# A change to a kernel

A Trainium2 kernel in raw Bass for eight cores. Each change is traced through the code before it is run; then its result is given, and at the end why.

## The inputs

From the reference program:

~~~python
kernel_name = 'mk_conv_preact_d4_conv_nhwc256_r4_4f69e1'
~~~

The reference program's inputs, by name, type and shape, before any split over the cores:

~~~text
x: float32 [2, 64, 64, 64]
L0_conv_kernel: float32 [3, 3, 2, 32, 64]
L0_conv_bias: float32 [64]
L1_conv_W: float32 [64, 64]
L2_conv_W: float32 [64, 64]
L3_conv_W_in: float32 [256, 64]
L3_conv_conv_w: float32 [128, 1, 4]
L3_conv_conv_b: float32 [128]
L3_conv_W_out: float32 [64, 128]
~~~

## The kernel

This version passes the check below. Parts that the changes do not touch are left out, as marked.

~~~python
from contextlib import ExitStack
import concourse.bass as bass
from concourse import mybir
F32 = mybir.dt.float32
F16 = mybir.dt.float16
U32 = mybir.dt.uint32
ALU = mybir.AluOpType
ACT = mybir.ActivationFunctionType
CORES = 8
B, IMG, C = 2, 64, 64
SHARES = CORES // B
T = IMG * IMG
HALVES = 2
HC = HALVES * C
HT = T // HALVES
HROWS = IMG // HALVES
QT = T // SHARES
SEAMS = SHARES
CTX = C // 2
LAYERS = 2
BANK = 512
CHUNKS = HT // BANK
TILES = T // 128
HTILES = HT // 128
DI = 128
TAPS = 4
GN_EPS = 1e-5
SIM_EPS = 1e-12
XN_SCALE = 256.0
P_SCALE = 2.0 ** 14
RELU_SCALE = P_SCALE ** 0.5 / XN_SCALE ** 2
T_SCALE = 16.0
EXPONENT = 0x7F800000
STEP_TILES = 4
STEPS = TILES // STEP_TILES
GROUPS = T // BANK
LSTEPS = GROUPS * STEPS
PCOLS = STEP_TILES * BANK
AHEAD = 4
R_SLOTS, P_SLOTS, H_SLOTS = 4, 4, 4
PAIRS = (0, 2, 6)
LAST_WHOLE = 4
FIRST_DVE_SQUARES = (0, 1, 3)
VALUE_STEPS = (2, 4)
def is_whole(step):
    return step < STEPS or step % (STEPS // HALVES) == STEPS // HALVES - 1 or step >= LSTEPS - LAST_WHOLE
def squared_by_dve(step):
    group, p = divmod(step, STEPS)
    if group == 0:
        return step in FIRST_DVE_SQUARES + (STEPS - 1,)
    return is_whole(step) and step < LSTEPS - LAST_WHOLE and (p == STEPS - 1 or group % 2 == 1)
def steps_done(kind, layer, step, others=False):
    return sum((kind(i) != others) * (layer + (i <= step)) for i in range(LSTEPS))
NORMED = (3, 2, 0, 1)
VALUES_ORDER = (3, 2, 0, 1)
SQUARED_BY_ACT = (slice(0, BANK), slice(BANK, 2 * BANK), slice(2 * BANK, 2 * BANK + BANK // 2))
SQUARED_BY_DVE = (slice(3 * BANK, HT), slice(2 * BANK + BANK // 2, 3 * BANK))
LOW_AHEAD_OF_POOL = 2
SPREAD_BANKS = (4, 5)
VBATCH = 4
VALUE_BATCHES = HTILES // VBATCH
ROWS = BANK // IMG
LEAD = TAPS
STRIP_ROWS = HROWS + 2
TAP_ROWS = {0: 0, 2: CTX, 1: 2 * CTX}
CENTRE_ROW = 3 * CTX
NORM_PACK = 4
LAST_ROW = (HTILES // NORM_PACK - 1) * HALVES
CONST_WIDTHS = (128, HC, 128, LAST_ROW + 32, SEAMS)
START_WARM = 13
WARM_PRODUCTS = ((0, 8), (10, 3), (6, 8), (10, 12))
OWN = 4
PIECE = QT // OWN
def half_of(h):
    return slice(h * C, (h + 1) * C)
def chunk(n):
    return slice(n * BANK, (n + 1) * BANK)
def own_piece(n):
    return slice(n * PIECE, (n + 1) * PIECE)
def strip_part(n):
    return 0 if n == 0 else n * ROWS + 2, (n + 1) * ROWS + 2
STRIP_INNER = slice(1, IMG - 1)
STRIP_EDGES = (
    (slice(TAP_ROWS[0], TAP_ROWS[0] + CTX), slice(IMG - 1, IMG)),
    (slice(TAP_ROWS[2], TAP_ROWS[2] + CTX), slice(0, 1)),
    (slice(TAP_ROWS[1], CENTRE_ROW + CTX), slice(0, IMG, IMG - 1)),
)
class Chain:
    def __init__(self, eng, sem):
        self.eng, self.sem, self.n = eng, sem, 0
    def link(self, ins):
        self.n += 1
        ins.then_inc(self.sem, 1)
        self.eng.wait_ge(self.sem, self.n)
def build(nc, x, x_strips, constants, conv_k, conv_b, w1, w2, w_in, dw_w, dw_b, w_out, out):
    with ExitStack() as ctx:
        def sb(name, shape, dt=F32):
            return ctx.enter_context(nc.sbuf_tensor(name, shape, dt))
        def sem(name):
            return ctx.enter_context(nc.semaphore(name))
        X = sb("X", [HC, HT])
        Xn = sb("Xn", [HC, HT])
        Hn, Hsq = sb("Hn", [HC, HT]), sb("Hsq", [HC, HT])
        XS = sb("XS", [128, T], F16)
        XR = sb("XR", [128, T], F16)
        TS = sb("TS", [128, HALVES, HTILES, 2 * C], F16)
# ... lines 107 to 118 left out
        y_unscale = sb("y_unscale", [HC, LAYERS])
        w_in_nat = sb("w_in_nat", [DI, 2, C])
        w_out_nat = sb("w_out_nat", [C, DI])
        dw = sb("dw", [DI, TAPS])
        dw_bias = sb("dw_bias", [DI, 1])
        w_taps_nat = sb("w_taps_nat", [DI, TAPS, C])
        w_taps = sb("w_taps", [128, 2, DI])
        gate_abs = sb("gate_abs", [DI, C])
        gate_max = sb("gate_max", [DI, 1])
        gate_pow = sb("gate_pow", [DI, 1])
        gate_inv = sb("gate_inv", [DI, 1])
        gate_unscale = sb("gate_unscale", [DI, 1])
        gate_nat = sb("gate_nat", [DI, C])
        gate_t = sb("gate_t", [C, DI])
        gate_hi = sb("gate_hi", [2 * C, DI], F16)
        gate_lo = sb("gate_lo", [2 * C, DI], F16)
        w_outT = sb("w_outT", [DI, C])
        bn = sb("bn", [HC, CHUNKS, 6])
        mv = sb("mv", [HC, 2])
        gmean = sb("gmean", [HC, 1])
        dev2 = sb("dev2", [HC, 1])
        eps, unread = sb("eps", [HC, 1]), sb("unread", [HC, 1])
        gvar = sb("gvar", [HC, 1])
        gstd = sb("gstd", [HC, 1])
        rstd0 = sb("rstd0", [HC, 1])
        newton = sb("newton", [HC, 1])
        rhalf = sb("rhalf", [HC, 1])
        mhalf = sb("mhalf", [HC, 1])
        rstd = sb("rstd", [HC, 1])
        nshift = sb("nshift", [HC, 1])
        row_of = sb("row_of", [128, HTILES, HC])
        n2, nrm, nrt, inv = (sb(n, [128, 128]) for n in ("n2", "nrm", "nrt", "inv"))
        TW = sb("TW", [128, HALVES, HTILES, C])
        Rr = [sb(f"R{i}", [128, PCOLS])[:] for i in range(R_SLOTS)]
        Pp = [sb(f"P{i}", [128, PCOLS])[:] for i in range(P_SLOTS)]
# ... lines 154 to 158 left out
        before = sb("before", [HC, TAPS - 1])
# ... lines 160 to 163 left out
        PS = ctx.enter_context(nc.psum_tensor("PS", [128, 8, BANK], F32))
        def value_sums(v):
            return PS[:, v, :].rearrange("p (k h d) -> p h k d", h=HALVES, d=C)
# ... lines 167 to 172 left out
        dve_step, epi_step = sem("dve_step"), sem("epi_step")
        wsq_ready, wnorm_ready, wstd_in, wstd_ready, wscaled_ready = (
            sem(n) for n in ("wsq_ready", "wnorm_ready", "wstd_in", "wstd_ready", "wscaled_ready"))
        wgate_ready, gate_lo_ready = sem("wgate_ready"), sem("gate_lo_ready")
        wtaps_ready, wtapsT_ready, w_last_ready = sem("wtaps_ready"), sem("wtapsT_ready"), sem("w_last_ready")
        stats_ready, gmean_ready, dev2_ready, gvar_ready, std_ready, norm_ready = (
            sem(n) for n in ("stats_ready", "gmean_ready", "dev2_ready", "gvar_ready", "std_ready", "norm_ready"))
        strip_dve_ready, strip_act_ready, conv_ready, x_updated = (
            sem(n) for n in ("strip_dve_ready", "strip_act_ready", "conv_ready", "x_updated"))
        h_ready, hsq_ready, hsq_dve_ready, n2_ready, n2max_ready, nrm_ready, inv_ready = (
            sem(n) for n in ("h_ready", "hsq_ready", "hsq_dve_ready", "n2_ready", "n2max_ready", "nrm_ready", "inv_ready"))
        bc_ready, xn_ready = sem("bc_ready"), sem("xn_ready")
        hi_ready = [sem(f"hi{h}_ready") for h in range(HALVES)]
        lo_ready = [sem(f"lo{h}_ready") for h in range(HALVES)]
        first_hi_crossed, first_lo_crossed = sem("first_hi_crossed"), sem("first_lo_crossed")
        keys_moved = [sem(f"keys{i}_moved") for i in range(CHUNKS)]
        queries_moved = [None] + [sem(f"queries{i}_moved") for i in range(1, GROUPS)]
        t_ready, thi_ready, tlo_ready = sem("t_ready"), sem("thi_ready"), sem("tlo_ready")
        s_ready, relu_done, sq_done, whole_ready, ph_done, pl_ready, pv_done, y_used, tw_ready = (
            sem(n) for n in ("s_ready", "relu_done", "sq_done", "whole_ready", "ph_done", "pl_ready", "pv_done", "y_used",
                             "tw_ready"))
        def wait_squared(eng, layer, step):
            if squared_by_dve(step):
                eng.wait_ge(whole_ready, steps_done(squared_by_dve, layer, step))
            else:
                eng.wait_ge(sq_done, steps_done(squared_by_dve, layer, step, others=True))
        def wait_split(eng, layer, step):
            eng.wait_ge(pl_ready, steps_done(is_whole, layer, step, others=True))
        def wait_weights_used(eng, layer, step):
            if is_whole(step):
                eng.wait_ge(pv_done, layer * LSTEPS + step + 1)
            else:
                wait_split(eng, layer, step)
        before_normed, before_ready, seq_first_ready, seq_second_ready, h_hi_ready, h_lo_ready = (
# ... lines 207 to 210 left out
        ZEROS = 5
        CONV_LOADS = 7
        block = ctx.enter_context(nc.Block())
        @block.sync
        def _(sp):
            for n in range(CHUNKS):
                sp.dma_start(X[:, chunk(n)], x[n]).then_inc(x_loaded[n], 16)
            sp.dma_start(consts[:], constants).then_inc(consts_loaded, 16)
            for n in range(CHUNKS):
                first, end = strip_part(n)
                sp.dma_start(strips[:, :, first:end, :], x_strips[:, :, first:end, :]).then_inc(strip_loaded[n], 16)
                if n == 0:
                    for kx in (0, 2):
# ... lines 224 to 229 left out
                    for h in range(HALVES):
                        sp.dma_start(conv_bias[half_of(h), :], conv_b.rearrange("(f o) -> f o", o=1)).then_inc(
                            conv_w_loaded, 16)
                if n == 1:
                    for l, w in enumerate((w1, w2)):
                        for h in range(HALVES):
                            sp.dma_start(w_diag[half_of(h), l, half_of(h)], w).then_inc(sim_w_loaded, 16)
            sp.dma_start(w_in_nat[:], w_in.rearrange("(s d) c -> d s c", s=2)).then_inc(ssm_w_loaded, 16)
            sp.dma_start(dw[:], dw_w.rearrange("d o k -> d (o k)")).then_inc(ssm_w_loaded, 16)
            sp.dma_start(dw_bias[:], dw_b.rearrange("(d o) -> d o", o=1)).then_inc(ssm_w_loaded, 16)
            sp.dma_start(w_out_nat[:], w_out).then_inc(ssm_w_loaded, 16)
            for layer in range(LAYERS):
                for i in range(CHUNKS):
                    own, cols = chunk(i), chunk(CHUNKS + i)
                    sp.wait_ge(hi_ready[1], layer * CHUNKS + i + 1)
                    sp.dma_start(XS[0:C, cols], XR[C:HC, cols]).then_inc(keys_moved[i], 16)
                    if i >= 1:
                        sp.wait_ge(lo_ready[0], layer * CHUNKS + i + 1)
                        sp.dma_start(XR[C:HC, own], XS[0:C, own]).then_inc(queries_moved[i], 16)
                        sp.dma_start(XR[0:C, own], XS[C:HC, own]).then_inc(queries_moved[i], 16)
                    sp.wait_ge(lo_ready[1], layer * CHUNKS + i + 1)
                    sp.dma_start(XR[0:C, cols], XS[C:HC, cols]).then_inc(queries_moved[CHUNKS + i], 16)
            for n in range(OWN):
                sp.wait_ge(x_final, n + 1)
# ... lines 254 to 256 left out
        def _(pool):
# ... lines 258 to 268 left out
            for side, ky in enumerate((0, 2)):
                for k in range(SEAMS):
                    nc.gpsimd.tensor_tensor(conv_seam[:, side, k, :], conv_w[:, ky, :],
                                            mask[:, k:k + 1].to_broadcast([128, C]), ALU.mult).then_inc(seam_w_ready, 1)
            pool.wait_ge(sim_w_loaded, 16 * LAYERS * HALVES)
            nc.gpsimd.tensor_tensor(w_sq[:], w_diag[:], w_diag[:], ALU.mult).then_inc(wsq_ready, 1)
            rows = half_of(1)
            for layer in range(LAYERS):
# ... lines 277 to 295 left out
        def _(act):
            def group_std(done):
                act.wait_ge(gmean_ready, done)
                nc.scalar.activation(dev2[:], PS[:, 6, 0:1], ACT.Square, bias=mv[:, 0:1], scale=-1.0).then_inc(dev2_ready, 1)
                act.wait_ge(gvar_ready, done)
                nc.scalar.activation(gstd[:], PS[:, 4, 0:1], ACT.Sqrt, bias=eps[:]).then_inc(std_ready, 1)
# ... lines 302 to 305 left out
            for n in range(CHUNKS):
                act.wait_ge(strip_loaded[n], 16)
                first, end = strip_part(n)
                part = strip[1][:, first:end, STRIP_INNER]
                nc.scalar.activation(part, part, ACT.Identity, bias=nshift[:], scale=rstd[:]).then_inc(strip_act_ready, 1)
            act.wait_ge(wstd_in, 1)
            nc.scalar.activation(w_pow[:], w_pow[:], ACT.Sqrt).then_inc(wstd_ready, 1)
            for layer in range(LAYERS):
# ... lines 314 to 325 left out
                for n, v in enumerate(VALUES_ORDER):
# ... lines 327 to 329 left out
                    act.wait_ge(t_ready, layer * VALUE_BATCHES + n + 1)
                    nc.scalar.activation(TW[:, :, v * VBATCH:(v + 1) * VBATCH, :], value_sums(v), ACT.Copy).then_inc(
                        tw_ready, 1)
                def high_part(i):
                    act.wait_ge(xn_ready, layer * CHUNKS + i + 1)
                    cols = chunk(i)
                    nc.scalar.activation(XS[0:C, cols], Xn[0:C, cols], ACT.Copy).then_inc(hi_ready[0], 1)
                    if i == 0:
                        nc.scalar.activation(XR[C:HC, cols], Xn[0:C, cols], ACT.Copy).then_inc(first_hi_crossed, 1)
                def relu(step, parts=range(2)):
                    at = layer * LSTEPS + step
                    if at >= R_SLOTS:
                        wait_squared(act, *divmod(at - R_SLOTS, LSTEPS))
                    for e in parts:
                        bank = PAIRS[(step * 2 + e) % len(PAIRS)]
                        act.wait_ge(s_ready, at * 2 + e + 1)
                        nc.scalar.activation(Rr[step % R_SLOTS][:, e * 2 * BANK:(e + 1) * 2 * BANK],
                                             PS[:, bank:bank + 2, :].rearrange("p z n -> p (z n)"),
                                             ACT.Relu, scale=RELU_SCALE).then_inc(relu_done, 1)
                def square(step):
                    at = layer * LSTEPS + step
                    act.wait_ge(relu_done, at * 2 + 2)
                    if at >= P_SLOTS:
                        wait_weights_used(act, *divmod(at - P_SLOTS, LSTEPS))
                    nc.scalar.activation(Pp[step % P_SLOTS], Rr[step % R_SLOTS], ACT.Square).then_inc(sq_done, 1)
                for i in range(CHUNKS - 1):
                    high_part(i)
# ... lines 357 to 373 left out
                nc.scalar.activation(Su[n], PS[:, n, 0:PIECE], ACT.Silu, bias=dw_bias[:, 0:1])
                nc.scalar.activation(Sz[n], PS[:, n, PIECE:2 * PIECE], ACT.Silu, scale=gate_unscale[:, 0:1]).then_inc(
                    silu_done, 1)
        @block.vector
        def _(dve):
            link = Chain(dve, dve_step).link
            for h in range(HALVES):
                nc.vector.memset(w_diag[half_of(h), :, half_of(1 - h)], 0.0).then_inc(zeros_ready, 1)
            nc.vector.memset(conv_w[TAP_ROWS[1]:TAP_ROWS[1] + CTX, 1, :], 0.0).then_inc(zeros_ready, 1)
            nc.vector.memset(conv_w[CENTRE_ROW:, 0:3:2, :], 0.0).then_inc(zeros_ready, 1)
            nc.vector.memset(eps[:], GN_EPS).then_inc(zeros_ready, 1)
            for n in range(CHUNKS):
                dve.wait_ge(x_loaded[n], 16)
                ins = nc.vector.bn_stats(bn[:, n, :], X[:, chunk(n)])
            link(ins)
            def group_norm(done, mean_column=0):
                nc.vector.bn_aggr(mv[:], bn[:].rearrange("p n s -> p (n s)")).then_inc(stats_ready, 1)
                dve.wait_ge(dev2_ready, done)
                nc.vector.tensor_copy(gmean[:], PS[:, 6, mean_column:mean_column + 1])
                dve.wait_ge(std_ready, done)
                nc.vector.reciprocal(rstd0[:], gstd[:])
                link(nc.vector.tensor_scalar(gvar[:], PS[:, 4, 0:1], GN_EPS, None, ALU.add))
                nc.vector.scalar_tensor_tensor(out=newton[:], in0=rstd0[:], scalar=rstd0[:, 0:1], in1=gvar[:],
                                               op0=ALU.mult, op1=ALU.mult)
                nc.vector.tensor_scalar(rhalf[:], rstd0[:], -0.5, None, ALU.mult)
                link(nc.vector.scalar_tensor_tensor(out=mhalf[:], in0=gmean[:], scalar=0.5, in1=rstd0[:],
                                                    op0=ALU.mult, op1=ALU.mult))
                nc.vector.scalar_tensor_tensor(out=rstd[:], in0=newton[:], scalar=-3.0, in1=rhalf[:],
                                               op0=ALU.add, op1=ALU.mult)
                nc.vector.scalar_tensor_tensor(out=nshift[:], in0=newton[:], scalar=-3.0, in1=mhalf[:],
                                               op0=ALU.add, op1=ALU.mult).then_inc(norm_ready, 1)
            def normalised(out_, in_, rows):
                return nc.vector.tensor_scalar(out_, in_, gmean[rows, 0:1], rstd[rows, 0:1], ALU.subtract, ALU.mult)
            group_norm(1, mean_column=1)
            dve.wait_ge(norm_ready, 1)
            for n in range(CHUNKS):
                dve.wait_ge(strip_loaded[n], 16)
                first, end = strip_part(n)
                part = strip[0][:, first:end, STRIP_INNER]
                normalised(part, part, slice(0, HC))
                for rows, edge in STRIP_EDGES:
                    part = strips[rows, :, first:end, edge]
                    ins = normalised(part, part, rows)
                ins.then_inc(strip_dve_ready, 1)
            def scale_value_weights():
                flat = "p l n -> p (l n)"
                dve.wait_ge(wnorm_ready, 1)
                nc.vector.tensor_scalar(w_pow[:].rearrange(flat), PS[:, 4, 0:LAYERS * HC], 1e-30, None,
                                        ALU.max).then_inc(wstd_in, 1)
                dve.wait_ge(wstd_ready, 1)
                bits = w_pow[:].rearrange(flat).bitcast(U32)
                link(nc.vector.tensor_scalar(bits, bits, EXPONENT, None, ALU.bitwise_and))
                mirrored = w_sq[:].rearrange(flat).bitcast(U32)
                link(nc.vector.tensor_scalar(mirrored, bits, EXPONENT, None, ALU.bitwise_xor))
                nc.vector.scalar_tensor_tensor(out=w_scaled[:], in0=w_diag[:], scalar=T_SCALE / 2, in1=w_sq[:],
                                               op0=ALU.mult, op1=ALU.mult).then_inc(wscaled_ready, 1)
            def output_scales():
                dve.wait_ge(wscaled_ready, 1)
                for l in range(LAYERS):
                    ins = nc.vector.scalar_tensor_tensor(out=w_sq[:, l, :], in0=w_pow[:, l, :],
                                                         scalar=1.0 / (T_SCALE * P_SCALE), in1=ident,
                                                         op0=ALU.mult, op1=ALU.mult)
                link(ins)
                link(nc.vector.tensor_reduce(out=y_unscale[:], in_=w_sq[:], axis=mybir.AxisListType.X, op=ALU.add))
            def last_weights():
                dve.wait_ge(ssm_w_loaded, 16 * 4)
                for i in range(TAPS):
                    ins = nc.vector.tensor_scalar(w_taps_nat[:, i, :], w_in_nat[:, 0, :], dw[:, TAPS - 1 - i:TAPS - i], None,
                                                  ALU.mult)
                ins.then_inc(wtaps_ready, 1)
                gate = w_in_nat[:, 1, :]
                link(nc.vector.scalar_tensor_tensor(out=gate_abs[:], in0=gate, scalar=-1.0, in1=gate, op0=ALU.mult,
# ... lines 446 to 451 left out
                nc.vector.tensor_scalar(gate_unscale[:], gate_pow[:], 1.0 / (T_SCALE * XN_SCALE), None, ALU.mult)
                nc.vector.tensor_scalar(gate_nat[:], gate, gate_inv[:, 0:1], T_SCALE, ALU.mult, ALU.mult).then_inc(
                    wgate_ready, 1)
            def split_gate():
                dve.wait_ge(w_last_ready, 1)
                for half in (half_of(0), half_of(1)):
                    nc.vector.tensor_tensor(gate_lo[half, :], gate_t[:], gate_hi[0:C, :], ALU.subtract).then_inc(
                        gate_lo_ready, 1)
            dve.wait_ge(conv_w_loaded, 16 * CONV_LOADS)
            for n in range(CHUNKS):
                dve.wait_ge(conv_ready, n + 1)
                nc.vector.scalar_tensor_tensor(out=X[:, chunk(n)], in0=PS[:, n, :], scalar=conv_bias[:, 0:1],
                                               in1=X[:, chunk(n)], op0=ALU.add, op1=ALU.add).then_inc(x_updated, 1)
                dve.wait_ge(x_updated, n + 1)
                ins = nc.vector.bn_stats(bn[:, n, :], X[:, chunk(n)])
                if n == 0:
                    scale_value_weights()
            link(ins)
            for layer in range(LAYERS):
                group_norm(layer + 2)
                dve.wait_ge(norm_ready, layer + 2)
                for n, i in enumerate(NORMED):
                    if n == CHUNKS - 1:
                        dve.wait_ge(n2_ready, layer + 1)
                        nc.vector.tensor_scalar(n2[:], PS[:, 7, 0:128], SIM_EPS, None, ALU.max).then_inc(n2max_ready, 1)
                    normalised(Hn[:, chunk(i)], X[:, chunk(i)], slice(0, HC)).then_inc(h_ready, 1)
                    if n < len(SQUARED_BY_DVE):
                        cols = SQUARED_BY_DVE[n]
                        dve.wait_ge(h_ready, layer * len(NORMED) + n + 1)
                        nc.vector.tensor_tensor(Hsq[:, cols], Hn[:, cols], Hn[:, cols], ALU.mult).then_inc(hsq_dve_ready, 1)
                dve.wait_ge(nrm_ready, layer + 1)
                link(nc.vector.reciprocal(nrm[:], nrm[:]))
                link(nc.vector.scalar_tensor_tensor(out=nrt[:], in0=nrm[:], scalar=-0.5 * XN_SCALE, in1=nrm[:],
                                                    op0=ALU.mult, op1=ALU.mult))
                link(nc.vector.tensor_tensor(nrt[:], nrt[:], n2[:], ALU.mult))
                nc.vector.scalar_tensor_tensor(out=inv[:], in0=nrt[:], scalar=1.5 * XN_SCALE, in1=nrm[:],
                                               op0=ALU.add, op1=ALU.mult).then_inc(inv_ready, 1)
                def value_parts(half):
                    dve.wait_ge(tw_ready, (layer + 1) * VALUE_BATCHES)
                    nc.vector.tensor_copy(TS[:, half, :, 0:C], TW[:, half]).then_inc(thi_ready, 1)
                    dve.wait_ge(thi_ready, layer * HALVES + half + 1)
                    nc.vector.tensor_tensor(TS[:, half, :, C:2 * C], TW[:, half], TS[:, half, :, 0:C],
                                            ALU.subtract).then_inc(tlo_ready, 1)
                def unit_vectors(i):
                    dve.wait_ge(bc_ready, layer * CHUNKS + i + 1)
                    cols = chunk(i)
                    nc.vector.tensor_tensor(Xn[:, cols], PS[:, SPREAD_BANKS[i % 2], :], Hn[:, cols], ALU.mult).then_inc(
                        xn_ready, 1)
                def low_part(i):
                    rows, cols = half_of(0), chunk(i)
                    dve.wait_ge(hi_ready[0], layer * CHUNKS + i + 1)
                    nc.vector.tensor_tensor(XS[C:HC, cols], Xn[rows, cols], XS[rows, cols], ALU.subtract).then_inc(
                        lo_ready[0], 1)
                    if i == 0:
                        dve.wait_ge(lo_ready[0], layer * CHUNKS + 1)
                        nc.vector.tensor_copy(XR[rows, cols], XS[C:HC, cols]).then_inc(first_lo_crossed, 1)
                unit_vectors(0)
                unit_vectors(1)
# ... lines 510 to 513 left out
                def part_hi(step):
                    at = layer * LSTEPS + step
                    wait_squared(dve, layer, step)
                    if at >= H_SLOTS:
                        dve.wait_ge(pv_done, at - H_SLOTS + 1)
                    nc.vector.tensor_copy(Ph[step % H_SLOTS], Pp[step % P_SLOTS]).then_inc(ph_done, 1)
                def part_lo(step):
                    dve.wait_ge(ph_done, steps_done(is_whole, layer, step, others=True))
                    nc.vector.tensor_tensor(Pl[step % H_SLOTS], Pp[step % P_SLOTS], Ph[step % H_SLOTS],
                                            ALU.subtract).then_inc(pl_ready, 1)
                def whole_square(step):
                    at = layer * LSTEPS + step
                    dve.wait_ge(relu_done, at * 2 + 2)
                    if at >= P_SLOTS:
                        wait_weights_used(dve, *divmod(at - P_SLOTS, LSTEPS))
                    relu = Rr[step % R_SLOTS]
                    nc.vector.tensor_tensor(Pp[step % P_SLOTS], relu, relu, ALU.mult).then_inc(whole_ready, 1)
                def epilogue(group, part):
                    rows, cols = half_of(group // CHUNKS), chunk(group % CHUNKS)
                    at = layer * GROUPS + group
                    if part == 0:
                        dve.wait_ge(pv_done, (at + 1) * STEPS)
                    else:
                        dve.wait_ge(epi_step, at + 1)
                    nc.vector.scalar_tensor_tensor(
                        out=X[rows, cols], in0=PS[part * C:(part + 1) * C, 4 + group % 2, :],
                        scalar=y_unscale[rows, layer:layer + 1], in1=X[rows, cols], op0=ALU.mult,
                        op1=ALU.add).then_inc(y_used if part else epi_step, 1)
                def statistics(n):
                    return nc.vector.bn_stats(bn[:, n, :], X[:, chunk(n)])
                for step in range(LSTEPS - LAST_WHOLE):
                    group, i = divmod(step, STEPS)
                    if squared_by_dve(step):
                        whole_square(step)
                    elif not is_whole(step):
                        part_hi(step)
                        part_lo(step)
                    if (layer, step) == (0, 6):
                        output_scales()
                    if (layer, step) == (0, 3 * STEPS + 1):
                        last_weights()
                    if (layer, step) == (1, 6):
                        split_gate()
                    if step in VALUE_STEPS:
                        value_parts(VALUE_STEPS.index(step))
                    if 1 <= group < GROUPS - 1 and i in (STEPS // 2, STEPS // 2 + 1):
                        epilogue(group - 1, i - STEPS // 2)
                    if CHUNKS < group < GROUPS - 1 and i == STEPS // 2 + 2:
                        dve.wait_ge(y_used, layer * GROUPS + group)
                        statistics(group - 1 - CHUNKS)
                for part in range(2):
                    epilogue(GROUPS - 2, part)
                dve.wait_ge(y_used, layer * GROUPS + GROUPS - 1)
                statistics(CHUNKS - 2)
                for part in range(2):
                    epilogue(GROUPS - 1, part)
                dve.wait_ge(y_used, (layer + 1) * GROUPS)
                link(statistics(CHUNKS - 1))
            group_norm(LAYERS + 2)
            dve.wait_ge(norm_ready, LAYERS + 2)
            own = half_of(0)
            for n in range(OWN):
                at = LEAD - 1 + n * PIECE
                normalised(seq[0:C, at:at + PIECE], X[own, own_piece(n)], own).then_inc(seq_first_ready, 1)
            for n in range(OWN):
                tokens = seq[0:C, LEAD - 1 + n * PIECE:LEAD - 1 + (n + 1) * PIECE]
                dve.wait_ge(seq_first_ready, n + 1)
                nc.vector.tensor_scalar(Hs[0:C, own_piece(n)], tokens, XN_SCALE, None, ALU.mult).then_inc(h_hi_ready, 1)
                dve.wait_ge(h_hi_ready, n + 1)
                nc.vector.scalar_tensor_tensor(out=Hs[C:2 * C, own_piece(n)], in0=tokens, scalar=XN_SCALE,
                                               in1=Hs[0:C, own_piece(n)], op0=ALU.mult, op1=ALU.subtract).then_inc(
                    h_lo_ready, 1)
            def into_image(n):
                dve.wait_ge(o_ready, n + 1)
                nc.vector.tensor_tensor(X[own, own_piece(n)], PS[0:C, 4 + n, 0:PIECE], X[own, own_piece(n)],
                                        ALU.add).then_inc(x_final, 1)
            for n in range(OWN):
                dve.wait_ge(silu_done, n + 1)
                nc.vector.scalar_tensor_tensor(out=Yg[n], in0=Su[n], scalar=4.0, in1=Sz[n],
                                               op0=ALU.mult, op1=ALU.mult).then_inc(gated_ready, 1)
                if n >= 1:
                    into_image(n - 1)
            into_image(OWN - 1)
        @block.tensor
        def _(pe):
            mm = nc.tensor.matmul
            def keep_warm(products):
                for _ in range(products):
                    mm(PS[:, 7, 0:128], ones[:], ones[:], start=True, stop=True)
            def group_means(done, means=quad_mean):
                keep_warm(WARM_PRODUCTS[done - 1][0])
                pe.wait_ge(stats_ready, done)
                ins = mm(PS[:, 6, 0:1], quad_mean, mv[:, 0:1], start=True, stop=True)
                if means is not quad_mean:
                    ins = mm(PS[:, 6, 1:2], means, mv[:, 0:1], start=True, stop=True)
                ins.then_inc(gmean_ready, 1)
                mm(PS[:, 4, 0:1], means, mv[:, 1:2], start=True, stop=False)
                pe.wait_ge(dev2_ready, done)
                mm(PS[:, 4, 0:1], means, dev2[:], start=False, stop=True).then_inc(gvar_ready, 1)
                keep_warm(WARM_PRODUCTS[done - 1][1])
            pe.wait_ge(ones_ready, 1)
# ... lines 615 to 619 left out
            for n in range(CHUNKS):
# ... lines 621 to 625 left out
                rest = slice(IMG, BANK) if seam_above else slice(0, BANK - IMG)
                def operand(h, ky, cols):
                    first = n * ROWS + ky + cols.start // IMG
                    return strip[h][:, first:first + (cols.stop - cols.start) // IMG, :].rearrange("p r w -> p (r w)")
# ... lines 630 to 638 left out
                for h in range(HALVES):
                    ins = mm(PS[half_of(h), n, :], conv_w[:, full_ky, :], operand(h, full_ky, slice(0, BANK)), start=False,
                             stop=True)
                ins.then_inc(conv_ready, 1)
                if n == 0:
                    pe.wait_ge(wsq_ready, 1)
                    mm(PS[:, 4, 0:LAYERS * HC], ones[:], w_sq[:].rearrange("p l n -> p (l n)"), start=True,
                       stop=True).then_inc(wnorm_ready, 1)
            def transpose_last_weights():
                pe.wait_ge(wtaps_ready, 1)
                for s in range(2):
                    nc.tensor.transpose(PS[:, 3, s * DI:(s + 1) * DI],
                                        w_taps_nat[:, 2 * s:2 * s + 2, :].rearrange("d t c -> d (t c)"), ident)
                pe.wait_ge(wgate_ready, 1)
                nc.tensor.transpose(PS[0:C, 3, 2 * DI:3 * DI], gate_nat[:], ident)
                nc.tensor.transpose(PS[:, 3, 3 * DI:3 * DI + C], w_out_nat[:], ident[0:C, 0:C]).then_inc(
                    wtapsT_ready, 1)
            for layer in range(LAYERS):
# ... lines 657 to 659 left out
                def values(v):
                    for i in range(VBATCH):
                        k = v * VBATCH + i
                        ins = mm(PS[:, v, i * HC:(i + 1) * HC],
                                 Hn[:, k * 128:(k + 1) * 128], w_scaled[:, layer, :], start=True, stop=True)
                    ins.then_inc(t_ready, 1)
                def spread(i):
                    if i >= 2:
                        pe.wait_ge(xn_ready, layer * CHUNKS + i - 1)
                    for k in range(STEP_TILES):
                        ins = mm(PS[:, SPREAD_BANKS[i % 2], k * 128:(k + 1) * 128], row_of[:, i * STEP_TILES + k, :], inv[:],
                                 start=True, stop=True)
                    ins.then_inc(bc_ready, 1)
                if layer == 0:
                    pe.wait_ge(rows_of_ready, HTILES // NORM_PACK)
                if layer == 0:
                    pe.wait_ge(wscaled_ready, 1)
                def wait_normed(v):
                    pe.wait_ge(h_ready, layer * len(NORMED) + NORMED.index(v) + 1)
                def squared_norms(cols, start=False, stop=False):
                    for k in range(cols.start // 128, cols.stop // 128):
                        at = LAST_ROW - k // NORM_PACK * HALVES
                        rows = slice(k % NORM_PACK * 32, (k % NORM_PACK + 1) * 32)
                        ins = mm(PS[rows, 7, 0:128], tile_rows[:, at:at + 32], Hsq[:, k * 128:(k + 1) * 128],
                                 start=start, stop=stop)
                    return ins
# ... lines 686 to 690 left out
                for n in range(2):
                    pe.wait_ge(hsq_ready, layer * len(SQUARED_BY_ACT) + n + 1)
                    squared_norms(SQUARED_BY_ACT[n], start=(n == 0))
                pe.wait_ge(hsq_dve_ready, layer * len(SQUARED_BY_DVE) + 1)
                squared_norms(SQUARED_BY_DVE[0])
                pe.wait_ge(hsq_ready, (layer + 1) * len(SQUARED_BY_ACT))
                squared_norms(SQUARED_BY_ACT[2], stop=True)
                pe.wait_ge(hsq_dve_ready, (layer + 1) * len(SQUARED_BY_DVE))
                squared_norms(SQUARED_BY_DVE[1], stop=True).then_inc(n2_ready, 1)
                for v in other_values:
# ... lines 701 to 705 left out
                def similarities(step):
                    group, p = divmod(step, STEPS)
                    queries, at = chunk(group), layer * LSTEPS + step
                    if group == 0:
                        half, i = divmod(p, CHUNKS)
                        pe.wait_ge(lo_ready[half], layer * CHUNKS + i + 1)
                        if half == 1:
                            pe.wait_ge(keys_moved[i], (layer + 1) * 16)
                        elif i == 0:
                            pe.wait_ge(first_hi_crossed, layer + 1)
                            pe.wait_ge(first_lo_crossed, layer + 1)
                    elif p == 0:
                        pe.wait_ge(queries_moved[group], (layer + 1) * (32 if group < CHUNKS else 16))
                    for jj in range(STEP_TILES):
                        pair = step * 2 + jj // 2
                        bank = PAIRS[pair % len(PAIRS)] + jj % 2
                        if jj % 2 == 0 and pair >= len(PAIRS):
                            pe.wait_ge(relu_done, layer * LSTEPS * 2 + pair - len(PAIRS) + 1)
                        if step == 0 and jj == 0:
                            pe.wait_ge(tw_ready, (layer + 1) * VALUE_BATCHES)
                        j = p * STEP_TILES + jj
                        keys = XS[:, j * 128:(j + 1) * 128]
                        mm(PS[:, bank, :], keys, XS[:, queries], start=True, stop=False)
                        ins = mm(PS[:, bank, :], keys, XR[:, queries], start=False, stop=True)
                        if jj % 2 == 1:
                            ins.then_inc(s_ready, 1)
                def weighted_sums(step):
                    group, p = divmod(step, STEPS)
                    at = layer * GROUPS + group
                    wait_split(pe, layer, step)
                    if p == 0 and at >= 2:
                        pe.wait_ge(y_used, at - 1)
                    if group == 1:
                        pe.wait_ge(tlo_ready, layer * HALVES + p * STEP_TILES // HTILES + 1)
                    for jj in range(STEP_TILES):
                        half, tile = divmod(p * STEP_TILES + jj, HTILES)
                        for part in (Ph, Pl):
                            ins = mm(PS[:, 4 + group % 2, :], TS[:, half, tile, :],
                                     part[step % H_SLOTS][:, jj * BANK:(jj + 1) * BANK],
                                     start=(p == 0 and jj == 0 and part is Ph),
                                     stop=(p == STEPS - 1 and jj == STEP_TILES - 1 and part is Pl))
                    ins.then_inc(pv_done, 1)
                def whole_weighted_sums(step):
                    group, p = divmod(step, STEPS)
                    wait_squared(pe, layer, step)
                    if step == 0:
                        pe.wait_ge(xn_ready, (layer + 1) * CHUNKS)
                    for jj in range(STEP_TILES):
                        half, tile = divmod(p * STEP_TILES + jj, HTILES)
                        ins = mm(PS[half_of(jj % 2), 4 + group % 2, :], TW[:, half, tile, :],
                                 Pp[step % P_SLOTS][:, jj * BANK:(jj + 1) * BANK], start=(p == 0 and jj < 2),
                                 stop=(p == STEPS - 1 and jj >= STEP_TILES - 2))
                    ins.then_inc(pv_done, 1)
                for step in range(LSTEPS):
                    for similar in range(0 if step == 0 else step + AHEAD, min(step + AHEAD + 1, LSTEPS)):
                        similarities(similar)
                    if is_whole(step):
                        whole_weighted_sums(step)
                    else:
                        weighted_sums(step)
            group_means(LAYERS + 2)
            pe.wait_ge(w_last_ready, 1)
            pe.wait_ge(gate_lo_ready, 2)
            pe.wait_ge(before_ready, 2)
            def out_product(n):
                pe.wait_ge(gated_ready, n + 1)
                mm(PS[0:C, 4 + n, 0:PIECE], w_outT[:], Yg[n], start=True, stop=True).then_inc(o_ready, 1)
            for n in range(OWN):
                pe.wait_ge(seq_first_ready, n + 1)
                pe.wait_ge(seq_second_ready, n + 1)
                at = LEAD - 1 + n * PIECE
                for s in range(2):
                    mm(PS[:, n, 0:PIECE], w_taps[:, s, :], seq[:, at - 2 * s:at - 2 * s + PIECE], start=(s == 0),
                       stop=(s == 1))
                pe.wait_ge(h_lo_ready, n + 1)
                mm(PS[:, n, PIECE:2 * PIECE], gate_hi[:], Hs[:, own_piece(n)], start=True, stop=False)
                mm(PS[:, n, PIECE:2 * PIECE], gate_lo[:], Hs[:, own_piece(n)], start=False, stop=True).then_inc(uz_ready, 1)
                if n >= 2:
                    out_product(n - 2)
            for n in range(OWN - 2, OWN):
                out_product(n)
_WEIGHTS = ['L0_conv_kernel', 'L0_conv_bias', 'L1_conv_W', 'L2_conv_W', 'L3_conv_W_in', 'L3_conv_conv_w',
            'L3_conv_conv_b', 'L3_conv_W_out']
def kernel(**inputs):
# ... lines 790 to 805 left out
        rows = turned.reshape(HALVES, HT, C).transpose(0, 2, 1).reshape(HC, HT)
# ... lines 807 to 819 left out
    args = [nc.dram_tensor(name, a.shape, _mybir.dt.from_np(a.dtype), kind="ExternalInput").ap()
            for name, a in cores[0].items()]
    args.append(nc.dram_tensor("out_0_dram", (C, QT), _mybir.dt.float32, kind="ExternalOutput").ap())
# ... lines 823 to 827 left out
~~~

## The check

Each version is built for the chip and then run in the instruction-level simulator with its race detector on. The run must end, and the outputs must be finite and agree with the reference within bounds. A version can fail by a data race, a semaphore race, a deadlock, NaN or inf, wrong values, a read of memory that it has not written, or a refusal by the build. The simulator fills memory that was never written with NaN and refuses most reads of bytes that still belong to an earlier tile. The race detector takes semaphore waits and drains, with what follows from them, as order. Queue order serves between TensorE's matmuls and transposes, except in the row-tile case below; on another engine it does not order a compute instruction's write after an earlier compute instruction's read, whatever the distance. It also counts as data races, when nothing orders them, two engines on one PSUM bank and 32-partition quadrant, reads included; two matmuls from different row tiles of one tiling mode into one bank and quadrant; and two Pool instructions in which different Q7 cores both read or both write the same 16 partitions, the cores being counted from each operand's start partition. A wait on an engine's compute instruction covers its earlier compute instructions. Most reads of SBUF or PSUM bytes last written under another tensor's name are refused, padding included.

## Change 1, to the kernel above

~~~diff
--- before.py
+++ after.py
@@ -40,6 +40,8 @@
 R_SLOTS, P_SLOTS, H_SLOTS = 4, 4, 4
 PAIRS = (0, 2, 6)
 LAST_WHOLE = 4
+LAST_APART = 2
+LAST_BANKS = (4, 6)
 FIRST_DVE_SQUARES = (0, 1, 3)
 VALUE_STEPS = (2, 4)
 def is_whole(step):
@@ -75,6 +77,9 @@
     return slice(h * C, (h + 1) * C)
 def chunk(n):
     return slice(n * BANK, (n + 1) * BANK)
+SHARED_COLS = [chunk(n) for n in range(CHUNKS - 1)] + [
+    slice(HT - BANK, HT - BANK // 2), slice(HT - BANK // 2, HT)]
+WITHIN_HALVES = (slice(0, BANK // 2), slice(BANK // 2, BANK))
 def own_piece(n):
     return slice(n * PIECE, (n + 1) * PIECE)
 def strip_part(n):
@@ -133,7 +138,7 @@
         gate_hi = sb("gate_hi", [2 * C, DI], F16)
         gate_lo = sb("gate_lo", [2 * C, DI], F16)
         w_outT = sb("w_outT", [DI, C])
-        bn = sb("bn", [HC, CHUNKS, 6])
+        bn = sb("bn", [HC, len(SHARED_COLS), 6])
         mv = sb("mv", [HC, 2])
         gmean = sb("gmean", [HC, 1])
         dev2 = sb("dev2", [HC, 1])
@@ -188,6 +193,7 @@
         keys_moved = [sem(f"keys{i}_moved") for i in range(CHUNKS)]
         queries_moved = [None] + [sem(f"queries{i}_moved") for i in range(1, GROUPS)]
         t_ready, thi_ready, tlo_ready = sem("t_ready"), sem("thi_ready"), sem("tlo_ready")
+        last_half_summed, last_added = sem("last_half_summed"), sem("last_added")
         s_ready, relu_done, sq_done, whole_ready, ph_done, pl_ready, pv_done, y_used, tw_ready = (
             sem(n) for n in ("s_ready", "relu_done", "sq_done", "whole_ready", "ph_done", "pl_ready", "pv_done", "y_used",
                              "tw_ready"))
@@ -386,8 +392,8 @@
                 dve.wait_ge(x_loaded[n], 16)
                 ins = nc.vector.bn_stats(bn[:, n, :], X[:, chunk(n)])
             link(ins)
-            def group_norm(done, mean_column=0):
-                nc.vector.bn_aggr(mv[:], bn[:].rearrange("p n s -> p (n s)")).then_inc(stats_ready, 1)
+            def group_norm(done, mean_column=0, entries=len(SHARED_COLS)):
+                nc.vector.bn_aggr(mv[:], bn[:, 0:entries, :].rearrange("p n s -> p (n s)")).then_inc(stats_ready, 1)
                 dve.wait_ge(dev2_ready, done)
                 nc.vector.tensor_copy(gmean[:], PS[:, 6, mean_column:mean_column + 1])
                 dve.wait_ge(std_ready, done)
@@ -404,7 +410,7 @@
                                                op0=ALU.add, op1=ALU.mult).then_inc(norm_ready, 1)
             def normalised(out_, in_, rows):
                 return nc.vector.tensor_scalar(out_, in_, gmean[rows, 0:1], rstd[rows, 0:1], ALU.subtract, ALU.mult)
-            group_norm(1, mean_column=1)
+            group_norm(1, mean_column=1, entries=CHUNKS)
             dve.wait_ge(norm_ready, 1)
             for n in range(CHUNKS):
                 dve.wait_ge(strip_loaded[n], 16)
@@ -468,7 +474,7 @@
                     scale_value_weights()
             link(ins)
             for layer in range(LAYERS):
-                group_norm(layer + 2)
+                group_norm(layer + 2, entries=CHUNKS if layer == 0 else len(SHARED_COLS))
                 dve.wait_ge(norm_ready, layer + 2)
                 for n, i in enumerate(NORMED):
                     if n == CHUNKS - 1:
@@ -540,7 +546,7 @@
                         scalar=y_unscale[rows, layer:layer + 1], in1=X[rows, cols], op0=ALU.mult,
                         op1=ALU.add).then_inc(y_used if part else epi_step, 1)
                 def statistics(n):
-                    return nc.vector.bn_stats(bn[:, n, :], X[:, chunk(n)])
+                    return nc.vector.bn_stats(bn[:, n, :], X[:, SHARED_COLS[n]])
                 for step in range(LSTEPS - LAST_WHOLE):
                     group, i = divmod(step, STEPS)
                     if squared_by_dve(step):
@@ -565,10 +571,24 @@
                     epilogue(GROUPS - 2, part)
                 dve.wait_ge(y_used, layer * GROUPS + GROUPS - 1)
                 statistics(CHUNKS - 2)
-                for part in range(2):
-                    epilogue(GROUPS - 1, part)
-                dve.wait_ge(y_used, (layer + 1) * GROUPS)
-                link(statistics(CHUNKS - 1))
+                def add_last(bank, within, nth):
+                    group = GROUPS - 1
+                    rows, first = half_of(group // CHUNKS), group % CHUNKS * BANK
+                    cols = slice(first + within.start, first + within.stop)
+                    for part in range(2):
+                        nc.vector.scalar_tensor_tensor(
+                            out=X[rows, cols], in0=PS[part * C:(part + 1) * C, bank, within],
+                            scalar=y_unscale[rows, layer:layer + 1], in1=X[rows, cols], op0=ALU.mult,
+                            op1=ALU.add).then_inc(last_added, 1)
+                        dve.wait_ge(last_added, (layer * 3 + nth) * 2 + part + 1)
+                dve.wait_ge(pv_done, (layer + 1) * LSTEPS - LAST_APART)
+                add_last(4 + (GROUPS - 1) % 2, slice(0, BANK), 0)
+                for n, within in enumerate(WITHIN_HALVES):
+                    dve.wait_ge(last_half_summed, layer * 2 + n + 1)
+                    add_last(LAST_BANKS[n], within, n + 1)
+                    ins = statistics(CHUNKS - 1 + n)
+                dve.sem_inc(y_used, 1)
+                link(ins)
             group_norm(LAYERS + 2)
             dve.wait_ge(norm_ready, LAYERS + 2)
             own = half_of(0)
@@ -745,6 +765,25 @@
                                      start=(p == 0 and jj == 0 and part is Ph),
                                      stop=(p == STEPS - 1 and jj == STEP_TILES - 1 and part is Pl))
                     ins.then_inc(pv_done, 1)
+                def last_sums():
+                    group = GROUPS - 1
+                    pe.wait_ge(y_used, layer * GROUPS + group)
+                    pe.wait_ge(relu_done, (layer + 1) * LSTEPS * 2)
+                    for cols, bank in zip(WITHIN_HALVES, LAST_BANKS):
+                        for step in range(LSTEPS - LAST_APART, LSTEPS):
+                            wait_squared(pe, layer, step)
+                            for jj in range(STEP_TILES):
+                                half, tile = divmod(step % STEPS * STEP_TILES + jj, HTILES)
+                                ins = mm(PS[half_of(jj % 2), bank, cols], TW[:, half, tile, :],
+                                         Pp[step % P_SLOTS][:, jj * BANK + cols.start:jj * BANK + cols.stop],
+                                         start=(step == LSTEPS - LAST_APART and jj < 2),
+                                         stop=(step == LSTEPS - 1 and jj >= STEP_TILES - 2))
+                            if bank == LAST_BANKS[-1]:
+                                ins.then_inc(pv_done, 1)
+                        if bank == LAST_BANKS[0]:
+                            ins.then_inc(last_half_summed, 1)
+                    pe.wait_ge(pv_done, (layer + 1) * LSTEPS)
+                    pe.sem_inc(last_half_summed, 1)
                 def whole_weighted_sums(step):
                     group, p = divmod(step, STEPS)
                     wait_squared(pe, layer, step)
@@ -754,15 +793,16 @@
                         half, tile = divmod(p * STEP_TILES + jj, HTILES)
                         ins = mm(PS[half_of(jj % 2), 4 + group % 2, :], TW[:, half, tile, :],
                                  Pp[step % P_SLOTS][:, jj * BANK:(jj + 1) * BANK], start=(p == 0 and jj < 2),
-                                 stop=(p == STEPS - 1 and jj >= STEP_TILES - 2))
+                                 stop=(step in (LSTEPS - LAST_APART - 1, group * STEPS + STEPS - 1) and jj >= STEP_TILES - 2))
                     ins.then_inc(pv_done, 1)
-                for step in range(LSTEPS):
+                for step in range(LSTEPS - LAST_APART):
                     for similar in range(0 if step == 0 else step + AHEAD, min(step + AHEAD + 1, LSTEPS)):
                         similarities(similar)
                     if is_whole(step):
                         whole_weighted_sums(step)
                     else:
                         weighted_sums(step)
+                last_sums()
             group_means(LAYERS + 2)
             pe.wait_ge(w_last_ready, 1)
             pe.wait_ge(gate_lo_ready, 2)
~~~

### Trace

1. The diff in order:
   - It adds `LAST_APART = 2`, `LAST_BANKS = (4, 6)`, `SHARED_COLS` (five column ranges) and `WITHIN_HALVES`.
   - `bn` grows from 4 to 5 entries of 6.
   - Semaphores `last_half_summed` and `last_added` are new.
   - `group_norm` takes `entries`, and `bn_aggr` reads `bn[:, 0:entries, :]`.
   - `statistics(n)` reads `SHARED_COLS[n]`.
   - On the Vector engine, `epilogue(GROUPS - 1, part)`, its `y_used` wait and the last statistics give way to `add_last` three times (banks 5, 4, 6), two statistics and `dve.sem_inc(y_used, 1)`.
   - On TensorE, `last_sums` puts steps 62 and 63 into bank 4 columns 0:256 and bank 6 columns 256:512. The stop flag moves, and the main loop ends at step 61.

2. Constants: T = 4096, TILES = 32, STEPS = 8, GROUPS = 8, LSTEPS = 64, HT = 2048, CHUNKS = 4. Group 7 is steps 56 to 63, in bank 4 + 7 % 2 = 5. `SHARED_COLS` is 0:512, 512:1024, 1024:1536, 1536:1792, 1792:2048.

3. `bn`: is entry 4 read before it is written? `group_norm(1, mean_column=1, entries=CHUNKS)` reads four entries, and layer 0's `group_norm(2, ...)` reads four, which the conv loop wrote. Layer 1's `group_norm(3)` reads five. Layer 0 has by then written 0 and 1 (groups 5 and 6), 2 (`statistics(CHUNKS - 2)`), and 3 and 4 in the new loop. The slice is contiguous and 24 bytes per partition are added, so no unwritten read arises. The last two entries cover 256 columns each. The Trainium skill does not say how `bn_aggr` weights unequal counts. That would be a value question only.

4. Are `bn` writes ordered after the aggregate's read? `bn_aggr` increments `stats_ready`, TensorE waits on it, the chain goes on through `gmean_ready` and `dev2_ready`, and the Vector engine waits on `dev2_ready`. That orders the read before later statistics.

5. TensorE, layer 0, main loop to step 61. Similarities run ahead by 4, so step 59 issues similarities(63) and none is lost. Stop is now set at `LSTEPS - LAST_APART - 1` = 61, the last product into bank 5. `pv_done` stands at 62 afterwards.

6. `last_sums`: does bank 4 still hold group 6's sums? `pe.wait_ge(y_used, layer * GROUPS + group)` asks for 7. `y_used` rises once per `epilogue(g, 1)` for g = 0 to 6, so 7 means that group 6 has been read. Do banks 6 and 7 still feed a ReLU? `relu_done >= 128` is awaited, which is all 64 × 2 reads. Both are ordered.

7. The first-product flag: for step 62, jj = 0 starts partitions 0-63 and jj = 1 starts 64-127. By the PSUM page of the Trainium skill, a start clears one bank on the written quadrants only, so neither half destroys the other. jj = 2, 3 and step 63 accumulate in those columns. The Vector engine reads `PS[part * C:(part + 1) * C, bank, within]`, the same columns. Sums agree.

8. Counts: bank 4's last product gives `last_half_summed` 1. In bank 6, steps 62 and 63 each add to `pv_done`, giving 64. TensorE waits for 64 and only then runs `pe.sem_inc(last_half_summed, 1)`, giving 2. The PSUM page warns that a sequencer increment is no completion signal by itself. Here the wait on matmul-attached increments precedes it. The two increments are ordered, so there is no semaphore race.

9. The Vector engine in layer 0: `pv_done >= 62` precedes the bank 5 reads. TensorE meanwhile writes banks 4 and 6. Waiting for `last_half_summed >= 1` precedes bank 4 reads, while TensorE works in bank 6. `last_added` targets are (0*3+0)*2+1 = 1, 2, then 3, 4, then 5, 6; layer 1 starts at 7. Six increments per layer match. Each in-place add on X waits for its predecessor, and each statistics call follows those waits. No bank is shared at one time.

10. After layer 0, `group_means` writes bank 7 (warm products) at once, whose ReLU readers were awaited. It writes banks 6 and 4 only after `stats_ready`, which follows every Vector read. `dve.sem_inc(y_used, 1)` comes after the final `last_added` wait and takes `y_used` from 7 to 8, the same total as before.

11. A removed call also takes its other increment away. `epilogue` ends in `.then_inc(y_used if part else epi_step, 1)`. The call for group 7 used to add one to both semaphores. `y_used` has its replacement. Does `epi_step`? In the printed Vector code the remaining calls are `epilogue(group - 1, ...)` for group 1 to 6, hence groups 0 to 5, plus `epilogue(GROUPS - 2, part)`, group 6. That gives seven increments in layer 0. `add_last` increments only `last_added`, and no hunk adds to `epi_step`.

12. Who waits on it? `at = layer * GROUPS + group`, and part 1 runs `dve.wait_ge(epi_step, at + 1)`. In layer 0, group 0 has count 1 against 1, group 3 has 4 against 4, and group 6 has 7 against 7. In layer 1, group 0 has at = 8; its part 0 raises the count from 7 to 8, and part 1 waits for 9. Before the change the count was 8 at the layer's start, so 9 was reached. That exact fit also leaves no room for a hidden per-layer increment in unprinted lines.

13. Can anything later supply the ninth? The next increment is `epilogue(1, 0)`, behind the blocked wait in the same Vector queue. Layer 1 reaches that wait at group 1, i = 4, step 12. The part 0 wait there, `pv_done >= 72`, is reachable: TensorE and ScalarE need Vector work only up to step 12, and slot reuse in layer 1 asks for `pv_done` 63 and 64, which `last_sums` supplied. The Vector engine then stops. TensorE next runs out of split weights and ScalarE runs out of free slots.

14. Operands added: fp32 PSUM reads with SBUF X and scalar, one PSUM tensor each, as the PSUM page requires. The two SBUF inputs X and `y_unscale` start at partition 64 together. Moving slices are 256 wide in one bank. Nothing there would be refused.

15. Weighing: the bank hand-overs, stop flag, `pv_done`, `last_added`, `last_half_summed` and `y_used` all balance. The weighting of unequal statistics would show only at the output. The missing `epi_step` increment is certain on every schedule and is met in layer 1, before any output is stored. The forecast is a deadlock at `dve.wait_ge(epi_step, 9)` with the count held at 8.

Verdict before the run: it deadlocks (chance of passing: 3 in 100).

### Result

The version deadlocked.

~~~text
DeadlockException: Deadlock detected!
simulate(): machine quiescent with 9 timeline(s) still parked — deadlock:
  Core 0: DVE waits for an instruction of its own.
  Core 0: DVE is stuck at I-1789 (TensorScalarPtr, kernel.py:544): epi_step (Sem118) is 8 and must be >= 9. DVE I-1819 (TensorScalarPtr, kernel.py:544) would add 1, but comes 18 instructions after this wait, on the same engine; 5 more instructions would add to it.
  Core 0: PE is stuck at I-3795 (EventSemaphore, just before kernel.py:763): pl_ready (Sem175) is 44 and must be >= 45. DVE I-1794 (TensorTensor, kernel.py:528) would add 1, but comes 3 instructions after I-1789, where DVE is stuck; 33 more instructions would add to it.
  Core 0: SP is stuck at I-127 (DMACopy, kernel.py:260): x_final (Sem189) is 0 and must be >= 1. DVE I-2075 (TensorTensor, kernel.py:608) would add 1, but comes 169 instructions after I-1789, where DVE is stuck; 3 more instructions would add to it.
  Core 0: ACT is stuck at I-881 (EventSemaphore, just before kernel.py:352): whole_ready (Sem173) is 19 and must be >= 20. DVE I-1797 (TensorTensor, kernel.py:536) would add 1, but comes 5 instructions after I-1789, where DVE is stuck; 8 more instructions would add to it.
  Core 0: PL is stuck at I-200 (TensorScalarPtr, kernel.py:294): norm_ready (Sem134) is 3 and must be >= 4. DVE I-2048 (TensorScalarPtr, kernel.p
~~~

## Why change 1 failed

Another version passed the same check. Against the failing version:

~~~diff
--- before.py
+++ after.py
@@ -540,7 +540,7 @@
                     if part == 0:
                         dve.wait_ge(pv_done, (at + 1) * STEPS)
                     else:
-                        dve.wait_ge(epi_step, at + 1)
+                        dve.wait_ge(epi_step, layer * (GROUPS - 1) + group + 1)
                     nc.vector.scalar_tensor_tensor(
                         out=X[rows, cols], in0=PS[part * C:(part + 1) * C, 4 + group % 2, :],
                         scalar=y_unscale[rows, layer:layer + 1], in1=X[rows, cols], op0=ALU.mult,
~~~

The call removed for group 7 carried two increments: `.then_inc(y_used if part else epi_step, 1)`. The change replaces one, with `dve.sem_inc(y_used, 1)`. The replacement `add_last` increments only `last_added`, so `epi_step` rises by 7 per layer, once each for groups 0 to 6. The wait still counts 8 per layer: `at = layer * GROUPS + group` and `dve.wait_ge(epi_step, at + 1)`.

In layer 0 the counts fit. In layer 1, group 0, part 0 raises `epi_step` from 7 to 8, and part 1 waits for 9. The next increment comes from `epilogue(1, 0)`, later in the same Vector program. That is the message's "DVE waits for an instruction of its own": I-1789 waits, while I-1819 and five more would add. TensorE (`pl_ready`), ScalarE (`whole_ready`), Pool (`norm_ready`) and Sync (`x_final`) are parked behind it.

The repaired line, `layer * (GROUPS - 1) + group + 1`, asks for 8 there and 14 at group 6. Part 1 still waits for exactly its own part 0, so this cures the fault.

The rule is arithmetic in the code: a wait above what earlier instructions can supply is never met. The Trainium skill's debugging page lists unsatisfiable semaphore waits as a cause of hangs, so a chip would hang too; not run.

The trace in hindsight. The forecast was right. Steps 11 and 12 decided it: the lost `epi_step` increment, 7 against 8 per layer, and the wait for 9 at 8.

Step 13 is false in "reaches that wait at group 1, i = 4, step 12". That is part 0. Part 1, which holds the `epi_step` wait, runs at i = 5, step 13; the message's `pl_ready` of 44 agrees, being 39 from layer 0 and 5 from steps 8, 9, 10, 12 and 13.

Step 12 is right in "leaves no room for a hidden per-layer increment", though it gives only part of the reason. `wait_ge` would accept 10 as well as 9, but with such an increment part 1 of group 6 in layer 1 could pass at 15 before its own part 0 had finished. Its read of X would then be unordered after part 0's write, a data race in the version that passed. The message's count of 8 agrees.

The unequal-statistics doubt in step 3 is settled for the check: the passing version keeps those entries.

To carry over. When a change replaces a helper call that increments different semaphores on different arguments, list every increment the removed calls made and recompute each cumulative wait target, above all in the second layer.
